# A change to a kernel

A Trainium2 kernel in Tile. Each change is traced through the code before it is run; then its result is given, and at the end why.

## The inputs

From the reference program:

~~~python
kernel_name = 'mk_adj_preln_d4_adj_512_44c83b'
~~~

The reference program's inputs, by name, type and shape:

~~~text
x: float32 [3327, 512]
adj: int32 [3327, 3327]
L0_gnn_W: float32 [512, 512]
L0_gnn_a_src: float32 [8, 64]
L0_gnn_a_dst: float32 [8, 64]
L1_gnn_W: float32 [512, 512]
L1_gnn_a_l: float32 [4, 128]
L1_gnn_a_r: float32 [4, 128]
L2_gnn_W: float32 [512, 512]
L2_gnn_attn: float32 [1024, 1]
L3_gnn_W: float32 [8, 512, 64]
L3_gnn_a: float32 [8, 128]
~~~

## The kernel

This version passes the check below. Parts that the changes do not touch are left out, as marked.

~~~python
# ... lines 1 to 3 stand in the diff
from concourse import mybir
from concourse.ap import dram_disjoint_views
from concourse.masks import make_identity
# ... lines 7 to 12 stand in the diff
AX = mybir.AxisListType
P = 128
SLOPE = 0.2
EPS = 1e-5
TINY = 1e-37
HEADS = [8, 4, 1, 8]
SELF = [True, True, False, False]
ELU = [False, True, True, False]
BANK = 512
KMAX = 40
SEGS = 16
CAPS = [36, 25, 23, 22, 21, 21, 20, 20, 19, 19, 18, 18, 17, 17, 17, 16, 16, 15, 15, 15, 14, 14, 13, 13, 12, 11]
BOOST = 4096.0
# ... lines 26 to 31 stand in the diff
    nc = tc.nc
    N, F = adjT.shape[0], x.shape[1]
    NT = (N + P - 1) // P
    KC = F // P
    NL = len(HEADS)
    HF = F // 2
    def rows(t):
        return min(P, N - t * P)
    def width(blks):
        return len(blks) * P
    def split(n):
        cuts = [(NT * i + n - 1) // n for i in range(n + 1)]
        return [list(range(a, b)) for a, b in zip(cuts, cuts[1:])]
    EARLY = 1
    CHUNKS = [split(2), split(2), split(6), split(2)]
    WMAX = max(len(b) for c in CHUNKS for b in c) * P
    const = ctx.enter_context(tc.tile_pool(name="const", bufs=1))
    wpool = ctx.enter_context(tc.tile_pool(name="wpool", bufs=1))
    vpool = ctx.enter_context(tc.tile_pool(name="vpool", bufs=NT + EARLY))
    cpool = ctx.enter_context(tc.tile_pool(name="cpool", bufs=2))
    xpool = ctx.enter_context(tc.tile_pool(name="xpool", bufs=15))
    apool = ctx.enter_context(tc.tile_pool(name="apool", bufs=3))
    mpool = ctx.enter_context(tc.tile_pool(name="mpool", bufs=4))
    epool = ctx.enter_context(tc.tile_pool(name="epool", bufs=3))
    work = ctx.enter_context(tc.tile_pool(name="work", bufs=2))
    small = ctx.enter_context(tc.tile_pool(name="small", bufs=4))
    dram = ctx.enter_context(tc.tile_pool(name="dram", bufs=1, space=bass.MemoryType.DRAM))
    ps_o = ctx.enter_context(tc.tile_pool(name="ps_o", bufs=5, space=bass.MemoryType.PSUM))
    ps_t = ctx.enter_context(tc.tile_pool(name="ps_t", bufs=1, space=bass.MemoryType.PSUM))
    ps_v = ctx.enter_context(tc.tile_pool(name="ps_v", bufs=1, space=bass.MemoryType.PSUM))
    ident = const.tile([P, P], F32, name="ident")
    make_identity(nc, ident)
# ... lines 64 to 67 left out
    loops_d = [dram.tile([rows(t), NT * P], U8, name=f"loops_{t}") for t in range(NT)]
    plain_d = [dram.tile([rows(t), NT * P], U8, name=f"plain_{t}") for t in range(NT)]
    x_d = [[x[t * P:t * P + rows(t), :] for t in range(NT)]]
    for l in range(1, NL):
        x_d.append([dram.tile([rows(t), F], F32, name=f"x_{l}_{t}") for t in range(NT)])
    x_d.append([out[t * P:t * P + rows(t), :] for t in range(NT)])
    def first_mask(t, blks):
        p, c0, wd = rows(t), blks[0] * P, width(blks)
        a = epool.tile([P, WMAX], I32, name="a", tag="e")
        real = min(N - c0, wd)
        nc.sync.dma_start(a[:p, :real], adjT[t * P:t * P + p, c0:c0 + real])
        m = mpool.tile([P, WMAX], U8, name="m")
# ... lines 80 to 82 left out
        if t in blks:
            d0 = t * P - c0
            dg = work.tile([P, P], U8, name="dg")
            nc.vector.tensor_copy(dg[:p, :p], m[:p, d0:d0 + p])
            loop = work.tile([P, P], F32, name="loop")
            nc.vector.tensor_tensor(loop[:p, :p], a[:p, d0:d0 + p], ident[:p, :p], OP.add)
            nc.vector.tensor_scalar(m[:p, d0:d0 + p], loop[:p, :p], 0.0, None, OP.is_gt)
            nc.sync.dma_start(plain_d[t][:, t * P:t * P + p], dg[:p, :p])
            if d0:
                nc.sync.dma_start(plain_d[t][:, c0:t * P], m[:p, :d0])
            if d0 + p < wd:
                nc.sync.dma_start(plain_d[t][:, t * P + p:c0 + wd], m[:p, d0 + p:wd])
        else:
            nc.sync.dma_start(plain_d[t][:, c0:c0 + wd], m[:p, :wd])
        nc.sync.dma_start(loops_d[t][:, c0:c0 + wd], m[:p, :wd])
        return m
    def load_mask(l, t, blks):
        p, c0, wd = rows(t), blks[0] * P, width(blks)
        m = mpool.tile([P, WMAX], U8, name="m")
        nc.sync.dma_start(m[:p, :wd], (loops_d if SELF[l] else plain_d)[t][:, c0:c0 + wd])
        return m
    class Layer:
        def __init__(self, l):
            self.l, self.H, self.D = l, HEADS[l], F // HEADS[l]
            H, D = self.H, self.D
            self.DV = D + 1 if H > 1 else D
            self.w = wpool.tile([P, KC, 2, HF + 8], F32, name="w")
            for s in range(2):
                nc.scalar.dma_start(self.w[:, :, s, :HF],
                                    ws[l][:, s * HF:(s + 1) * HF].rearrange("(k p) n -> p k n", p=P))
            for s in range(2):
                av = work.tile([P, F], F32, name="av", tag="xn")
                nc.scalar.dma_start(av, bass.AP(tensor=avs[l].tensor, offset=avs[l].offset + s * F,
                                                ap=[[0, P], [1, F]]))
                for k in range(KC):
                    prod = work.tile([P, F], F32, name="prod", tag="y")
                    nc.vector.tensor_mul(prod.rearrange("p (s n) -> p s n", s=2),
                                         self.w[:, k, :, :HF],
                                         av.rearrange("p (s n) -> p s n", s=2))
                    nc.vector.tensor_reduce(self.w[:, k, s, HF:HF + H],
                                            prod.rearrange("p (h d) -> p h d", d=D), AX.X, OP.add)
            self.ab = cpool.tile([P, NT, 2, 8], F32, name="ab")
            nc.gpsimd.memset(self.ab, 0.0)
            self.c = cpool.tile([P, NT, 8], F32, name="c")
            self.hs = cpool.tile([P, NT, KC], F32, name="hs")
            self.aT = dram.tile([NT * H, P], F32, name=f"aT_{l}")
            self.vs = [None] * NT
        def project(self, t, xt):
# ... lines 131 to 135 left out
            ve = small.tile([P, 1], F32, name="ve")
            nc.gpsimd.tensor_scalar_add(ve[:p], mv[:p, 1:2], EPS)
            rstd = small.tile([P, 1], F32, name="rstd")
            nc.gpsimd.tensor_tensor(rstd[:p], ve[:p], minus_half[:p], OP.pow)
            xn = work.tile([P, F], F32, name="xn")
            nc.vector.tensor_scalar(xn[:p], xt[:p], mv[:p, 0:1], rstd[:p], OP.subtract, OP.mult)
            pt = ps_t.tile([P, KC, P], F32, name="pt")
# ... lines 143 to 170 left out
        def targets(self, tiles):
            H = self.H
            n = len(tiles) * H
            flat = work.tile([P, P], F32, name="flat")
            nc.gpsimd.tensor_copy(flat[:, :n].rearrange("p (t h) -> p t h", h=H),
                                  self.ab[:, tiles[0]:tiles[-1] + 1, 0, :H])
            pt = ps_t.tile([P, KC, P], F32, name="pt")
            nc.tensor.transpose(pt[:n, 0, :], flat[:, :n], ident)
            aTs = work.tile([P, P], F32, name="aTs")
            nc.vector.tensor_copy(aTs[:n], pt[:n, 0, :])
            nc.sync.dma_start(self.aT[tiles[0] * H:tiles[0] * H + n, :], aTs[:n])
# ... lines 182 to 199 left out
    def twice(ap, gap):
        return bass.AP(tensor=ap.tensor, offset=ap.offset,
                       ap=[list(ap.ap[0]), [gap, 2], list(ap.ap[-1])])
# ... lines 203 to 210 left out
    def attend(L, blks, heads, per_bank, xs, us, mean, first):
        l, H, D, DV = L.l, L.H, L.D, L.DV
# ... lines 213 to 215 left out
        slots = [every[i:i + per_bank] for i in range(0, len(every), per_bank)]
        po = [ps_o.tile([P, BANK], F32, name="po") for _ in slots]
        where = {hb: (o, i * DV) for o, s in zip(po, slots) for i, hb in enumerate(s)}
        acc = None
        if H == 1:
            acc = work.tile([P, 5 * P], F32, name="acc", bufs=1)
            nc.gpsimd.memset(acc[:, :wd], 0.0)
        for t in range(NT):
            p = rows(t)
            m = first_mask(t, blks) if first else load_mask(l, t, blks)
            for h, arow in zip(heads, arows):
                e = epool.tile([P, WMAX], F32, name="e")
                nc.scalar.activation(e[:p, :wd], arow[:p, :wd], AF.Relu, bias=-1.0,
                                     scale=L.ab[:p, t, 1, h:h + 1])
# ... lines 230 to 249 left out
        for o, slot in zip(po, slots):
            n = len(slot)
            if den1 is not None:
                i0 = slot[0][1] - blks[0]
                den = den1[:, 0, i0:i0 + n]
            else:
                den = o[:, :n * DV].rearrange("p (b d) -> p b d", d=DV)[:, :, D]
# ... lines 257 to 279 left out
    def load_x(l, t):
        xt = xpool.tile([P, F], F32, name="xt")
        nc.sync.dma_start(xt[:rows(t)], x_d[l][t])
        return xt
    L = Layer(0)
    for tiles in CHUNKS[0]:
# ... lines 286 to 288 left out
    for l in range(NL):
        H = L.H
        nxt = Layer(l + 1) if l + 1 < NL else None
        mean = None if SELF[l] else L.mean()
        group = 2 if H == 8 else 1
        per_bank = BANK // L.DV - (1 if H == 8 else 0)
        late = []
        for ci, blks in enumerate(CHUNKS[l]):
            xs = {b: load_x(l, b) for b in blks}
# ... lines 298 to 316 left out
        L = nxt
class Weights:
    def __init__(self, nc, pool, work, l, ws, avs):
        F = ws[l].shape[0]
        HF, KC = F // 2, F // P
        self.l, self.H, self.D = l, HEADS[l], F // HEADS[l]
        self.nc, self.work, self.HF = nc, work, HF
        self.w = pool.tile([P, KC, 2, HF + 8], F32, name="w")
        self.av = pool.tile([P, 2, F], F32, name="av", bufs=1)
        for s in range(2):
            nc.sync.dma_start(self.w[:, :, s, :HF],
                              ws[l][:, s * HF:(s + 1) * HF].rearrange("(k p) n -> p k n", p=P))
            nc.sync.dma_start(self.av[:, s, :], bass.AP(tensor=avs[l].tensor, offset=avs[l].offset + s * F,
                                                        ap=[[0, P], [1, F]]))
        if self.H < 8:
            nc.vector.memset(self.w[:, :, :, HF + self.H:], 0.0)
        self.left = [(s, k) for s in range(2) for k in range(KC)]
    def fold(self):
        if not self.left:
            return
        nc, HF = self.nc, self.HF
        s, k = self.left.pop(0)
        prod = self.work.tile([P, 2 * HF], F32, name="prod", bufs=1)
        nc.vector.tensor_mul(prod.rearrange("p (s n) -> p s n", s=2), self.w[:, k, :, :HF],
                             self.av[:, s, :].rearrange("p (s n) -> p s n", s=2))
        nc.vector.tensor_reduce(self.w[:, k, s, HF:HF + self.H],
                                prod.rearrange("p (h d) -> p h d", d=self.D), AX.X, OP.add)
def centred(nc, xt, small, work):
    st = small.tile([P, nc.vector.BN_STATS_DIM], F32, name="st")
    nc.vector.bn_stats(st, xt)
    mv = small.tile([P, nc.vector.BN_AGGR_DIM], F32, name="mv")
    nc.vector.bn_aggr(mv, st)
    xn = work.tile([P, xt.shape[1]], F32, name="xn")
    nc.vector.tensor_scalar(xn, xt, mv[:, 0:1], None, OP.subtract)
    ve = small.tile([P, 1], F32, name="ve")
    nc.vector.tensor_scalar_add(ve, mv[:, 1:2], EPS)
    return xn, ve
def rooted(nc, ve, small, half=None):
    rstd = small.tile([P, 1], F32, name="rstd")
    if half is not None:
        nc.gpsimd.tensor_tensor(rstd, ve, half, OP.pow)
        return rstd
    hv = small.tile([P, 1], F32, name="hv")
    nc.vector.tensor_scalar(hv, ve, -0.5, None, OP.mult)
    nc.vector.tensor_scalar(rstd.bitcast(I32), ve.bitcast(I32), -0.5, float(0x5F3759DF), OP.mult, OP.add)
    for _ in range(3):
        q = small.tile([P, 1], F32, name="q")
        nc.vector.tensor_scalar(q, rstd, rstd, hv, OP.mult, OP.mult)
        r2 = small.tile([P, 1], F32, name="rstd")
        nc.vector.tensor_scalar(r2, q, 1.5, rstd, OP.add, OP.mult)
        rstd = r2
    return rstd
def turned(nc, xn, ident, ps_t):
    KC = xn.shape[1] // P
    pt = ps_t.tile([P, KC, P], F32, name="pt")
    for k in range(KC):
        nc.tensor.transpose(pt[:, k, :], xn[:, k * P:(k + 1) * P], ident)
    return pt
def cut(nc, pt, work):
# ... lines 376 to 378 left out
def projected(nc, W, hT, ps_v):
    KC = hT.shape[1]
# ... lines 381 to 391 left out
def centred_by_scalar(nc, xt, small, work):
    F = xt.shape[1]
    waste = work.tile([P, F], F32, name="waste", bufs=1)
    sums = small.tile([P, 1], F32, name="sums")
    nc.scalar.activation(waste, xt, AF.Copy, accum_out=sums)
    nm = small.tile([P, 1], F32, name="nm")
    nc.vector.tensor_scalar(nm, sums, -1.0 / F, None, OP.mult)
    xn = work.tile([P, F], F32, name="xn")
    nc.scalar.activation(xn, xt, AF.Identity, bias=nm)
    squares = small.tile([P, 1], F32, name="squares")
    waste = work.tile([P, F], F32, name="waste", bufs=1)
    nc.scalar.activation(waste, xn, AF.Square, accum_out=squares)
    ve = small.tile([P, 1], F32, name="ve")
    nc.vector.tensor_scalar(ve, squares, 1.0 / F, EPS, OP.mult, OP.add)
    return xn, ve
class Slots:
    class Part:
        def __init__(self, pool, name, blocks):
            self.blocks, c = [], 0
            for t0, t1 in blocks:
                k = CAPS[t0]
                self.blocks.append((t0, t1, k, c))
                c += (t1 - t0) * k
            self.columns = c
            self.idx = pool.tile([P, c], I32, name="idx" + name)
            self.twice = pool.tile([P, c], I32, name="twice" + name)
    def __init__(self, pool, NT):
        self.parts = [self.Part(pool, "a", [(18, NT)]), self.Part(pool, "b", [(1, 18), (0, 1)])]
    def __call__(self, t, k, twice=False):
        for p in self.parts:
            for t0, t1, n, c in p.blocks:
                if t0 <= t < t1:
                    at = c + (t - t0) * n + k
                    return (p.twice if twice else p.idx)[:, at:at + 1]
@with_exitstack
def tile_gat_stack(ctx: ExitStack, tc: tile.TileContext, x, adj, adjT, ws, avs, out):
    nc = tc.nc
    NP, F = x.shape
    N = adjT.shape[0]
    NT = NP // P
    SEG = NP // SEGS
    BINS = KMAX + 1
    const = ctx.enter_context(tc.tile_pool(name="const", bufs=1))
    dram = ctx.enter_context(tc.tile_pool(name="dram", bufs=1, space=bass.MemoryType.DRAM))
    tabx = dram.tile([NP + 1, 2 * ROW], F32, name="tabx")
    tabs = [dram.tile([NP + 1, ROW], F32, name=f"tab{i}") for i in range(2)]
    ident = const.tile([P, P], F32, name="ident")
    make_identity(nc, ident)
    half = const.tile([P, 1], F32, name="half")
    nc.gpsimd.memset(half, -0.5)
    slots = Slots(const, NT)
    bad = const.tile([1, 1], I32, name="bad")
    late = ctx.enter_context(tc.tile_pool(name="late", bufs=1))
    L = late.tile([P, NT, KMAX], F32, name="L")
    low = late.tile([P, NT, P], F32, name="low")
    with ExitStack() as c1:
        once = c1.enter_context(tc.tile_pool(name="once", bufs=1))
        wpool = c1.enter_context(tc.tile_pool(name="w0", bufs=1))
        apool = c1.enter_context(tc.tile_pool(name="adj", bufs=3))
        kpool = c1.enter_context(tc.tile_pool(name="key", bufs=3))
        work = c1.enter_context(tc.tile_pool(name="work0", bufs=2))
        small = c1.enter_context(tc.tile_pool(name="small0", bufs=4))
        ps_t = c1.enter_context(tc.tile_pool(name="ps_t0", bufs=1, space=bass.MemoryType.PSUM))
# ... lines 455 to 466 left out
        def counting(n, step, base, channel):
            whole = once.tile([P, n], I32, name=f"whole{n}")
# ... lines 469 to 474 left out
        ahead, boost, bins, one = fixed[:, :P], fixed[:, P:2 * P], fixed[:, 2 * P:2 * P + BINS], fixed[:, 298:299]
        nc.scalar.activation(ahead, counting(P, 1, 0, 0), AF.Copy)
        nc.scalar.activation(boost, ident, AF.Copy, scale=BOOST)
# ... lines 478 to 488 left out
        total = once.tile([P, NT], F32, name="total")
        held = once.tile([P, NT], F32, name="held")
# ... lines 491 to 496 left out
        W = Weights(nc, wpool, work, 0, ws, avs)
        while W.left:
            W.fold()
        for t in range(NT):
# ... lines 501 to 506 left out
            waste = once.tile([P, NP], mybir.dt.bfloat16, name="waste")
# ... lines 508 to 518 left out
            nc.scalar.activation(L[:, t, :], kept, AF.Copy, scale=-1.0, bias=float(NP))
            junk = small.tile([P, BINS], F32, name="junk")
            deg = held[:, t:t + 1]
            nc.vector.scalar_tensor_tensor(junk[:, :KMAX], top, 0.0, one.to_broadcast([P, KMAX]), OP.is_gt,
                                           OP.mult, accum_out=deg)
            nc.vector.tensor_scalar(o[:, t, :], bins, deg, None, OP.is_equal)
            pn = ps_n.tile([P, BANK], F32, name="pn", bufs=1)
            nc.tensor.matmul(pn[:, :BINS], upper, o[:, t, :], start=True, stop=False)
            nc.tensor.matmul(pn[:, :BINS], ident, sofar, start=False, stop=True)
            junk = small.tile([P, BINS], F32, name="junk")
            nc.vector.scalar_tensor_tensor(junk, pn[:, :BINS], 1.0, o[:, t, :], OP.mult, OP.mult,
                                           accum_out=part[:, t:t + 1])
            count = ps_n.tile([P, BANK], F32, name="count", bufs=1)[:, :BINS]
            nc.tensor.matmul(count, ones, o[:, t, :], start=True, stop=False)
            nc.tensor.matmul(count, ident, sofar, start=False, stop=True)
            if t < NT - 1:
                sofar = once.tile([P, BINS], F32, name="sofar", bufs=2)
                nc.scalar.activation(sofar, count, AF.Copy)
            vx = work.tile([P, 2 * ROW], F32, name="vx", bufs=4)
            xt = vx[:, ROW:ROW + F]
            nc.gpsimd.memset(vx[:, ROW + F:], 0.0)
            nc.scalar.dma_start(xt, x[t * P:(t + 1) * P, :])
            xn, ve = centred_by_scalar(nc, xt, small, work)
            pv = projected(nc, W, cut(nc, turned(nc, xn, ident, ps_t), work), ps_v)
            rstd = rooted(nc, ve, small, half)
            nc.scalar.activation(vx[:, :ROW].rearrange("p (s n) -> p s n", s=2), pv[:, :, :ROW // 2], AF.Copy,
                                 scale=rstd)
            nc.sync.dma_start(tabx[t * P:(t + 1) * P, :], vx)
        with tc.manual_schedule(engines={mybir.EngineType.Pool, mybir.EngineType.PE,
                                         mybir.EngineType.DVE, mybir.EngineType.Activation}):
            nc.vector.tensor_scalar(L[:, :, 0], L[:, :, 0], BOOST, None, OP.add)
            nc.vector.tensor_tensor_scan(base[:, 1:], ones[:, :BINS], count, 0.0, OP.mult, OP.add)
            nc.vector.tensor_mul(o, o, base[:, :BINS].unsqueeze(1).to_broadcast([P, NT, BINS]))
            rank = small.tile([P, NT], F32, name="rank", bufs=1)
            nc.vector.tensor_reduce(rank, o, AX.X, OP.add)
            nc.vector.tensor_add(rank, rank, part)
            hi = small.tile([P, NT], F32, name="hi", bufs=1)
            nc.vector.tensor_scalar(hi, rank, 1.0 / P, -(P - 1) / 2.0 / P, OP.mult, OP.add)
            nc.vector.tensor_scalar(hi, hi, ROUND, -ROUND, OP.add, OP.add)
            lo = small.tile([P, NT], F32, name="lo", bufs=1)
            nc.vector.scalar_tensor_tensor(lo, hi, -float(P), rank, OP.mult, OP.add)
            wrong = small.tile([P, 3], F32, name="wrong", bufs=1)
            m1 = small.tile([P, NT], F32, name="m1", bufs=2)
            nc.vector.tensor_tensor(m1, held, total, OP.not_equal)
            nc.vector.tensor_reduce(wrong[:, 0:1], m1, AX.X, OP.add)
            m1 = small.tile([P, NT], F32, name="m1", bufs=2)
            nc.vector.tensor_tensor(m1, own, L[:, :, 0], OP.not_equal)
            nc.vector.tensor_reduce(wrong[:, 1:2], m1, AX.X, OP.add)
            junk = small.tile([P, BINS], F32, name="junk")
            nc.vector.tensor_tensor(junk, base[:, :BINS], limit, OP.is_gt)
            nc.vector.tensor_reduce(wrong[:, 2:3], junk, AX.X, OP.add)
            pn = ps_n.tile([P, BANK], F32, name="pn", bufs=1)
# ... lines 571 to 574 left out
            for i, part_ in enumerate(slots.parts):
                t0, t1 = min(b[0] for b in part_.blocks), max(b[1] for b in part_.blocks)
                high = fixed[:, 304:512] if i == 0 else ps_k.tile([P, BANK], F32, name="high")
                high = high[:, :NT * (t1 - t0)].rearrange("p (t h) -> p t h", h=t1 - t0)
                nc.vector.tensor_tensor(high, ahead[:, t0:t1].unsqueeze(1).to_broadcast([P, NT, t1 - t0]),
                                        hi.unsqueeze(2).to_broadcast([P, NT, t1 - t0]), OP.is_equal)
                n = part_.columns
                if i == 0:
                    (_, _, k, _), = part_.blocks
                    every = once.tile([P, NT, n], F32, name="every")
                    nc.vector.tensor_tensor(every.rearrange("p t (h k) -> p t h k", k=k),
                                            L[:, :, :k].unsqueeze(2).to_broadcast([P, NT, t1 - t0, k]),
                                            high.unsqueeze(3).to_broadcast([P, NT, t1 - t0, k]), OP.mult)
                pi = ps_i.tile([P, BANK], F32, name="pi")
                for t in range(NT):
                    if i == 0:
                        rhs = every[:, t, :]
                        nc.vector.tensor_scalar(low[:, t, :], ahead, lo[:, t:t + 1], None, OP.is_equal)
                    else:
                        rhs = late.tile([P, n], F32, name="rhs", bufs=2)
                        for b0, b1, k, c in part_.blocks:
                            nc.vector.tensor_tensor(
                                rhs[:, c:c + (b1 - b0) * k].rearrange("p (t k) -> p t k", k=k),
                                L[:, t, :k].unsqueeze(1).to_broadcast([P, b1 - b0, k]),
                                high[:, t, b0 - t0:b1 - t0].unsqueeze(2).to_broadcast([P, b1 - b0, k]), OP.mult)
                    nc.tensor.matmul(pi[:, :n], low[:, t, :], rhs, start=(t == 0), stop=(t == NT - 1))
                nc.scalar.activation(part_.idx, pi[:, :n], AF.Copy)
                nc.scalar.activation(part_.twice, pi[:, :n], AF.Copy, scale=2.0)
# ... lines 603 to 611 stand in the diff
    NL = len(HEADS)
    LOOK = 7
# ... lines 614 to 630 stand in the diff
    waiting = []
    def scatter():
        while waiting:
            dst, t, rows = waiting.pop(0)
            nc.gpsimd.indirect_dma_start(out=dst, out_offset=bass.IndirectOffsetOnAxis(ap=slots(t, 0), axis=0),
                                         in_=rows, in_offset=None)
    class Tile:
        def __init__(self, l, t, W):
            self.l, self.t, self.W = l, t, W
            first = GROUP - 1 if l == 0 else GROUP
            self.k0 = [0] + list(range(first, CAPS[t], GROUP))
            self.own = first - 1 if l == 0 else 0
            self.groups = []
        def fetch(self):
            l, t = self.l, self.t
            i = len(self.groups)
            k0 = self.k0[i]
            n = (self.k0 + [CAPS[t]])[i + 1] - k0
            g = gpool.tile([P, GROUP, ROW], F32, name="g")
            for q in range(n):
                if l > 0 and k0 + q == 0:
                    nc.sync.dma_start(g[:, 0, :], own_d[l % 2][t])
                elif l > 0:
                    gather(g[:, q, :], tabs[l % 2], slots(t, k0 + q))
                elif k0 + q == self.own:
                    gather(g[:, q:q + 2, :].rearrange("p q n -> p (q n)"), tabx, slots(t, 0))
                else:
                    gather(g[:, q, :], tabx.rearrange("r (s n) -> (r s) n", s=2),
                           slots(t, k0 + q + (k0 == 0), twice=True))
            self.groups.append((k0, n, g))
        def scored(self, i):
            H = HEADS[self.l]
# ... lines 663 to 672 stand in the diff
            z = small.tile([P, GROUP, 8], F32, name="z")[:, :n, :H]
            nc.vector.tensor_tensor(z, g[:, :n, ROW - 8:ROW - 8 + H],
                                    self.s.unsqueeze(1).to_broadcast([P, n, H]), OP.add)
            nc.vector.scalar_tensor_tensor(z, z, SLOPE, z, OP.mult, OP.max)
            nc.scalar.activation(self.wt[:, k0:k0 + n, :H], z, AF.Exp)
            if self.l == 0 and i == 0:
                nc.scalar.activation(xs[self.t], g[:, n, :F], AF.Copy)
        def group(self, i):
            H, K, wt = HEADS[self.l], CAPS[self.t], self.wt
            D = F // H
            k0, n, g = self.groups[i]
            if H == 1:
                for q in range(n):
                    v = g[:, q, :].rearrange("p (s m) -> p s m", s=2)[:, :, :F // 2]
                    acc = self.acc[(k0 + q) % 2].rearrange("p (s m) -> p s m", s=2)
                    w = wt[:, k0 + q, 0:1]
                    if k0 + q < 2:
                        nc.vector.tensor_scalar(acc, v, w, None, OP.mult)
# ... lines 691 to 697 stand in the diff
                                        v.rearrange("p s (h d) -> p s h d", d=D),
                                        wt[:, k0 + q, :H].rearrange("p (s h) -> p s h", s=2)
                                        .unsqueeze(3).to_broadcast([P, 2, H // 2, D]), OP.mult)
            for q in range(n):
                nc.tensor.matmul(self.po, ident, m[:, q, :], start=(k0 + q == 0), stop=(k0 + q == K - 1))
        def divisors(self):
            H, K = HEADS[self.l], CAPS[self.t]
            den = self.den = small.tile([P, 8], F32, name="den")
            nc.vector.tensor_reduce(den[:, :H], self.wt[:, :K, :H].rearrange("p k h -> p h k"), AX.X, OP.add)
            nc.vector.tensor_scalar_max(den[:, :H], den[:, :H], TINY)
            nc.vector.reciprocal(den[:, :H], den[:, :H])
# ... lines 709 to 718 stand in the diff
            nc.vector.tensor_tensor(y, y, den[:, :H].unsqueeze(2).to_broadcast([P, H, F // H]), OP.mult)
        def bent(self):
            if ELU[self.l]:
                neg = work.tile([P, F], F32, name="neg", bufs=1)
                nc.scalar.activation(neg, self.y, AF.Relu, scale=-1.0)
                self.ex = work.tile([P, F], F32, name="ex", bufs=1)
                nc.scalar.activation(self.ex, neg, AF.Exp, scale=-1.0)
        def added(self):
# ... lines 727 to 741 stand in the diff
        def project(self):
            if self.W is not None:
                self.pv = projected(nc, self.W, self.hT, ps_v)
        def rows(self):
            if self.W is not None:
# ... lines 747 to 796 stand in the diff
    import concourse.bacc as bacc
    from concourse.bass_utils import run_bass_kernel_spmd
    def pair(a, b):
        return np.ascontiguousarray(np.stack([np.asarray(a).reshape(-1), np.asarray(b).reshape(-1)]))
    W0, W3 = np.asarray(L0_gnn_W), np.asarray(L3_gnn_W)
    a2, a3 = np.asarray(L2_gnn_attn), np.asarray(L3_gnn_a)
    F, d3 = W0.shape[1], W3.shape[2]
    N = np.asarray(x).shape[0]
    pad = -N % P
    lists = np.pad(np.asarray(adj), ((0, pad), (0, pad)))
    lists[N:, N:] = np.eye(pad, dtype=lists.dtype)
    arrays = {
        "x": np.pad(np.asarray(x), ((0, pad), (0, 0))),
        "adj": lists,
        "adjT": np.ascontiguousarray(np.asarray(adj).T),
        "w0": np.ascontiguousarray(W0.T),
        "w1": np.asarray(L1_gnn_W),
        "w2": np.asarray(L2_gnn_W),
        "w3": np.ascontiguousarray(W3.transpose(1, 0, 2)).reshape(F, -1),
        "a0": pair(L0_gnn_a_src, L0_gnn_a_dst),
        "a1": pair(L1_gnn_a_l, L1_gnn_a_r),
        "a2": pair(a2[:F], a2[F:]),
        "a3": pair(a3[:, :d3], a3[:, d3:]),
    }
    arrays = {f"in_{k}": np.ascontiguousarray(v) for k, v in arrays.items()}
# ... lines 822 to 825 left out
    with tile.TileContext(nc) as tc:
# ... lines 827 to 830 left out
~~~

## The check

Each version is built for the chip and then run in the instruction-level simulator with its race detector on. The run must end, and the outputs must be finite and agree with the reference within bounds. A version can fail by a data race, a semaphore race, a deadlock, NaN or inf, wrong values, a read of memory that it has not written, or a refusal by the build. The simulator fills memory that was never written with NaN and refuses most reads of bytes that still belong to an earlier tile. Tile gives a tile its slot at its first write; tiles of one tag take their slots in the order in which the code first writes them, while other ready work may be reordered; a deadlock over slots is found when the kernel is built. The race detector takes semaphore waits and drains, with what follows from them, as order. Queue order serves between TensorE's matmuls and transposes, except in the row-tile case below; on another engine it does not order a compute instruction's write after an earlier compute instruction's read, whatever the distance. It also counts as data races, when nothing orders them, two engines on one PSUM bank and 32-partition quadrant, reads included; two matmuls from different row tiles of one tiling mode into one bank and quadrant; and two Pool instructions in which different Q7 cores both read or both write the same 16 partitions, the cores being counted from each operand's start partition. A wait on an engine's compute instruction covers its earlier compute instructions. Most reads of SBUF or PSUM bytes last written under another tensor's name are refused, padding included.

## Change 1, to the kernel above

~~~diff
--- before.py
+++ after.py
@@ -1,3 +1,4 @@
+import itertools
 from contextlib import ExitStack
 import concourse.bass as bass
 import concourse.tile as tile
@@ -7,6 +8,7 @@
 from concourse._compat import with_exitstack
 F32 = mybir.dt.float32
 U8 = mybir.dt.uint8
+BF16 = mybir.dt.bfloat16
 I32 = mybir.dt.int32
 AF = mybir.ActivationFunctionType
 OP = mybir.AluOpType
@@ -26,6 +28,7 @@
 FAR = -30000.0
 ROW = 528
 GROUP = 4
+ND = 9
 ROUND = 1.5 * 2.0 ** 23
 @with_exitstack
 def tile_gat_dense(ctx: ExitStack, tc: tile.TileContext, x, adjT, ws, avs, out):
@@ -603,9 +606,9 @@
     with tc.If(nc.values_load(bad[0:1, 0:1]) > 0) as cond:
         tile_gat_dense(tc, x[:N, :], adjT, ws, avs, out)
     with cond.Else():
-        tile_gat_lists(tc, x, ws, avs, out, ident, slots, tabx, tabs)
+        tile_gat_lists(tc, x, adj, ws, avs, out, ident, half, slots, low, tabx, tabs)
 @with_exitstack
-def tile_gat_lists(ctx: ExitStack, tc: tile.TileContext, x, ws, avs, out, ident, slots, tabx, tabs):
+def tile_gat_lists(ctx: ExitStack, tc: tile.TileContext, x, adj, ws, avs, out, ident, half, slots, low, tabx, tabs):
     nc = tc.nc
     NP, F = x.shape
     NT = NP // P
@@ -614,17 +617,22 @@
     xpool = ctx.enter_context(tc.tile_pool(name="xpool", bufs=1))
     wpool = ctx.enter_context(tc.tile_pool(name="wpool", bufs=2))
     gpool = ctx.enter_context(tc.tile_pool(name="gpool", bufs=LOOK))
-    mpool = ctx.enter_context(tc.tile_pool(name="mpool", bufs=3))
     spool = ctx.enter_context(tc.tile_pool(name="spool", bufs=2))
     work = ctx.enter_context(tc.tile_pool(name="work", bufs=2))
     small = ctx.enter_context(tc.tile_pool(name="small", bufs=4))
     dram = ctx.enter_context(tc.tile_pool(name="dram", bufs=1, space=bass.MemoryType.DRAM))
-    ps_o = ctx.enter_context(tc.tile_pool(name="ps_o", bufs=4, space=bass.MemoryType.PSUM))
-    ps_t = ctx.enter_context(tc.tile_pool(name="ps_t", bufs=2, space=bass.MemoryType.PSUM))
     ps_v = ctx.enter_context(tc.tile_pool(name="ps_v", bufs=1, space=bass.MemoryType.PSUM))
     xs = [xpool.tile([P, F], F32, name=f"x{t}") for t in range(NT)]
     own_d = [[dram.tile([P, ROW], F32, name=f"own{i}_{t}") for t in range(NT)] for i in range(2)]
     tabs_v = [dram_disjoint_views(t[:, :], NT) for t in tabs]
+    wide = 3 * P
+    masks = [dram.tile([NT, P, wide], U8, name=f"mask{p}") for p in range(ND // 3)]
+    ident_b = spool.tile([P, P], BF16, name="ident_b", bufs=1)
+    nc.scalar.activation(ident_b, ident, AF.Copy)
+    one = spool.tile([P, 1], F32, name="one", bufs=1)
+    nc.vector.memset(one, 1.0)
+    odd = spool.tile([P, ND], I32, name="odd", bufs=1)
+    low = low.rearrange("p t n -> p (t n)")
     def gather(out_, table, which):
         nc.gpsimd.indirect_dma_start(out=out_, out_offset=None, in_=table,
                                      in_offset=bass.IndirectOffsetOnAxis(ap=which, axis=0))
@@ -663,10 +671,10 @@
             k0, n, g = self.groups[i]
             if i == 0:
                 if H > 1:
-                    self.po = ps_o.tile([P, BANK], F32, name="bank")
+                    self.po, pw = [pools["o"].tile([P, BANK], F32, name="bank") for _ in range(2)]
                 else:
-                    self.acc = [ps_o.tile([P, BANK], F32, name="bank") for _ in range(2)]
-                pw = ps_o.tile([P, BANK], F32, name="bank") if H > 1 else spool.tile([P, KMAX * 8 + 8], F32, name="pw")
+                    self.acc = [pools["o"].tile([P, BANK], F32, name="bank") for _ in range(2)]
+                    pw = spool.tile([P, KMAX * 8 + 8], F32, name="pw")
                 self.wt = pw[:, :KMAX * 8].rearrange("p (k h) -> p k h", h=8)
                 self.s = pw[:, KMAX * 8:KMAX * 8 + H]
                 nc.vector.tensor_copy(self.s, g[:, self.own, F // 2:F // 2 + H])
@@ -691,7 +699,7 @@
                     else:
                         nc.vector.scalar_tensor_tensor(acc, v, w, acc, OP.mult, OP.add)
                 return
-            m = mpool.tile([P, GROUP, F], F32, name="m")
+            m = pools["m"].tile([P, GROUP, F], F32, name="m")
             for q in range(n):
                 v = g[:, q, :].rearrange("p (s m) -> p s m", s=2)[:, :, :F // 2]
                 nc.vector.tensor_tensor(m[:, q, :].rearrange("p (s h d) -> p s h d", s=2, d=D),
@@ -709,10 +717,10 @@
         def means(self):
             H, den = HEADS[self.l], self.den
             if H == 1:
-                self.y = self.acc[0]
+                self.y = next(ys)
                 rest = work.tile([P, F], F32, name="rest", tag="neg", bufs=1)
                 nc.vector.tensor_scalar(rest, self.acc[1], den[:, 0:1], None, OP.mult)
-                nc.vector.scalar_tensor_tensor(self.y, self.y, den[:, 0:1], rest, OP.mult, OP.add)
+                nc.vector.scalar_tensor_tensor(self.y, self.acc[0], den[:, 0:1], rest, OP.mult, OP.add)
                 return
             self.y = self.po
             y = self.y.rearrange("p (h d) -> p h d", h=H)
@@ -727,15 +735,29 @@
             y, xt = self.y, xs[self.t]
             if ELU[self.l]:
                 nc.vector.scalar_tensor_tensor(y, self.ex, -1.0, y, OP.add, OP.max)
-            nc.vector.tensor_add(xt, xt, y)
             if self.W is None:
+                nc.vector.tensor_add(xt, xt, y)
                 waiting.append((out_v[self.t], self.t, xt))
-            else:
-                self.xn, ve = centred(nc, xt, small, work)
-                self.rstd = rooted(nc, ve, small)
+                return
+            total = small.tile([P, 1], F32, name="total")
+            nc.vector.scalar_tensor_tensor(xt, y, 1.0, xt, OP.mult, OP.add, accum_out=total)
+            self.nm = small.tile([P, 1], F32, name="nm")
+            nc.vector.tensor_scalar(self.nm, total, -1.0 / F, None, OP.mult)
+        def centre(self):
+            if self.W is not None:
+                self.xn = work.tile([P, F], F32, name="xn")
+                nc.scalar.activation(self.xn, xs[self.t], AF.Identity, bias=self.nm)
+                waste = work.tile([P, F], BF16, name="waste", bufs=1)
+                self.squares = small.tile([P, 1], F32, name="squares")
+                nc.scalar.activation(waste, self.xn, AF.Square, accum_out=self.squares)
+        def root(self):
+            if self.W is not None:
+                ve = small.tile([P, 1], F32, name="ve")
+                nc.vector.tensor_scalar(ve, self.squares, 1.0 / F, EPS, OP.mult, OP.add)
+                self.rstd = rooted(nc, ve, small, half if HEADS[self.l] == 1 else None)
         def turn(self):
             if self.W is not None:
-                self.pt = turned(nc, self.xn, ident, ps_t)
+                self.pt = turned(nc, self.xn, ident, pools["t"])
         def cut(self):
             if self.W is not None:
                 self.hT = cut(nc, self.pt, work)
@@ -747,50 +769,191 @@
                 v = scaled(nc, self.pv, self.rstd, work)
                 nc.sync.dma_start(own_d[(self.l + 1) % 2][self.t], v)
                 waiting.append((tabs_v[(self.l + 1) % 2][self.t], self.t, v))
+        def ends(self, s):
+            b = s + 1 if ELU[self.l] else s
+            for d, place, piece in [(s + 1, "scored", self.bent), (b, "last", self.added),
+                                    (b + 1, "scored", self.centre), (b + 1, "last", self.root),
+                                    (b + 2, "first", self.turn), (b + 3, "scored", self.cut),
+                                    (b + 3, "last", self.project), (b + 5, "scored", self.rows),
+                                    (b + 5, "last", scatter)]:
+                later(d, place, piece)
+        def finish(self, s):
+            a = s if HEADS[self.l] == 1 else s + 2
+            later(s, "last", self.divisors)
+            later(a, "last", self.means)
+            self.ends(a)
+    class Mask:
+        def __init__(self, t, side):
+            self.t, self.side, self.k0 = t, side, [0]
+        def fetch(self):
+            n = NP // 2
+            g = gpool.tile([P, GROUP, ROW], F32, name="g")
+            self.a = g.rearrange("p q n -> p (q n)")[:, :n].bitcast(I32)
+            if self.side:
+                nc.scalar.activation(odd[:, self.t:self.t + 1], slots(self.t, 0, twice=True), AF.Copy, bias=1.0)
+            gather(self.a, adj.rearrange("r (s n) -> (r s) n", s=2),
+                   odd[:, self.t:self.t + 1] if self.side else slots(self.t, 0, twice=True))
+        def scored(self, i):
+            pass
+        def group(self, i):
+            n = NP // 2
+            m = pools["m"].tile([P, GROUP, F], F32, name="m").rearrange("p q n -> p (q n)")
+            self.m, self.u = m.bitcast(BF16)[:, :n], m.bitcast(U8)[:, 4 * F * 2:4 * F * 2 + n]
+            nc.scalar.activation(self.m, self.a, AF.Copy)
+        def turn(self, c0, c1):
+            def piece():
+                self.pt = pools["t"].tile([P, 8 * P], BF16, name="pt")
+                for c in range(c0, c1):
+                    nc.tensor.transpose(self.pt[:, (c - c0) * P:(c - c0 + 1) * P], self.m[:, c * P:(c + 1) * P], ident_b)
+            return piece
+        def keep(self, c0, c1):
+            def piece():
+                u = self.u[:, c0 * P:c1 * P]
+                nc.scalar.activation(u, self.pt[:, :(c1 - c0) * P], AF.Copy)
+                p, q = divmod(self.t, 3)
+                j = self.side * NT // 2
+                nc.sync.dma_start(masks[p][j + c0:j + c1, :, q * P:(q + 1) * P].rearrange("j p c -> p j c"),
+                                  u.rearrange("p (j c) -> p j c", c=P))
+            return piece
+        def finish(self, s):
+            for i, (c0, c1) in enumerate([(0, 7), (7, NT // 2)]):
+                later(s + 1 + i, "first", self.turn(c0, c1))
+                later(s + 1 + i, "scored", self.keep(c0, c1))
+    class Whole(Tile):
+        def means(self):
+            self.y = low[:, self.t % 3 * F:(self.t % 3 + 1) * F]
+            nc.vector.tensor_scalar(self.y, self.po, self.den, None, OP.mult)
+    class Wholes:
+        def __init__(self, l, W):
+            self.l, self.tiles = l, [Whole(l, t, W) for t in range(ND)]
+            self.s = pools["e"].tile([P, ND], F32, name="s", bufs=1)
+            for t in range(ND):
+                nc.sync.dma_start(self.s[:, t:t + 1], own_d[l % 2][t][:, F // 2:F // 2 + 1])
+            self.b, self.c, self.mc = [pools["e"].tile([P, NT], F32, name=n, bufs=1) for n in ("b", "c", "mc")]
+            self.v, self.e, self.mk = {}, {}, {}
+        def targets(self, p):
+            pa = pools["t"].tile([P, F // P, P], F32, name="pt")
+            for q in range(3):
+                nc.tensor.matmul(pa[:, q, :], self.s[:, 3 * p + q:3 * p + q + 1].to_broadcast([P, P]), ident,
+                                 start=True, stop=True)
+            self.a = low[:, 5 * F + p % 2 * wide:5 * F + (p % 2 + 1) * wide]
+            nc.scalar.activation(self.a, pa[:, :3, :], AF.Exp, scale=1.0 - SLOPE)
+        def load(self, p, j):
+            v = self.v[p, j] = pools["e"].tile([P, ROW], F32, name="ve", bufs=4)
+            nc.sync.dma_start(v, tabs[self.l % 2][j * P:(j + 1) * P, :])
+            mk = self.mk[p, j] = pools["e"].tile([P, wide], U8, name="mk", bufs=3)
+            nc.sync.dma_start(mk, masks[p][j])
+        def weights(self, p, j):
+            b, c, mc = [t[:, j:j + 1] for t in (self.b, self.c, self.mc)]
+            if p == 0:
+                d = self.v[p, j][:, ROW - 8:ROW - 7]
+                nc.scalar.activation(b, d, AF.Exp)
+                nc.scalar.activation(c, d, AF.Exp, scale=SLOPE)
+                nc.scalar.activation(mc, c, AF.Copy, scale=-1.0)
+            self.r = pools["e"].tile([P, wide], F32, name="r", bufs=3)
+            nc.scalar.activation(self.r, self.a, AF.Relu, scale=b, bias=mc)
+        def masked(self, p, j):
+            e = self.e[p, j] = pools["e"].tile([P, wide], F32, name="em", bufs=4)
+            nc.vector.scalar_tensor_tensor(e, self.r, self.c[:, j:j + 1], self.mk.pop((p, j)), OP.add, OP.mult)
+            if j == 0:
+                self.sums = pools["e"].tile([P, wide], F32, name="sums", bufs=2)
+                nc.vector.tensor_copy(self.sums, e)
+            else:
+                nc.vector.tensor_add(self.sums, self.sums, e)
+        def products(self, p, j):
+            e, v = self.e.pop((p, j)), self.v.pop((p, j))
+            for q in range(3):
+                tl = self.tiles[3 * p + q]
+                if j == 0:
+                    tl.po = pools["w"].tile([P, BANK], F32, name="whole")
+                nc.tensor.matmul(tl.po.rearrange("p (s m) -> p s m", s=2), e[:, q * P:(q + 1) * P],
+                                 v.rearrange("p (s m) -> p s m", s=2)[:, :, :F // 2],
+                                 start=(j == 0), stop=(j == NT - 1))
+        def divisors(self, p):
+            self.pd = pools["t"].tile([P, F // P, P], F32, name="pt")
+            for q in range(3):
+                nc.tensor.matmul(self.pd[:, 0, q:q + 1], self.sums[:, q * P:(q + 1) * P], one, start=True, stop=True)
+        def means(self, p):
+            den = small.tile([P, 3], F32, name="den3")
+            nc.vector.reciprocal(den, self.pd[:, 0, :3])
+            for q in range(3):
+                tl = self.tiles[3 * p + q]
+                tl.den = den[:, q:q + 1]
+                tl.means()
+        def place(self, n):
+            per = n // (ND // 3)
+            later(-1, "first", lambda: self.targets(0))
+            for p in range(ND // 3):
+                s0 = p * per
+                if p > 0:
+                    later(s0 - 2, "first", lambda p=p: self.targets(p))
+                for j in range(NT):
+                    s = s0 + j * (per - 2) // NT
+                    later(max(s - 2, -1), "first", lambda p=p, j=j: self.load(p, j))
+                    later(s, "scored", lambda p=p, j=j: (self.weights(p, j), self.masked(p, j)))
+                    later(s + 1, "first", lambda p=p, j=j: self.products(p, j))
+                later(s + 1, "first", lambda p=p: self.divisors(p))
+                later(s + 2, "last", lambda p=p: self.means(p))
+                for q in range(3):
+                    self.tiles[3 * p + q].ends(s + 2 + q)
+    at = {}
+    def later(s, place, piece):
+        at.setdefault((s, place), []).append(piece)
     out_v = dram_disjoint_views(out, NT)
     ctx.enter_context(tc.manual_schedule(engines={mybir.EngineType.Pool, mybir.EngineType.PE,
                                                   mybir.EngineType.DVE, mybir.EngineType.Activation}))
     order = list(reversed(range(NT)))
+    ys = itertools.cycle([low[:, 3 * F:4 * F], low[:, 4 * F:5 * F]])
     W = None
     following = Weights(nc, wpool, work, 1, ws, avs)
     for l in range(NL):
         W, following = following, None
-        tiles = [Tile(l, t, W) for t in order]
-        steps = [(tl, i) for tl in tiles for i in range(len(tl.k0))]
-        at = {}
-        fetched = 0
-        for s in range(-1, len(steps) + 9):
-            def do(place):
-                for piece in at.pop((s, place), []):
-                    piece()
-            while fetched < min(len(steps), s + LOOK):
-                steps[fetched][0].fetch()
-                fetched += 1
-            do("first")
-            if s + 1 < len(steps):
-                steps[s + 1][0].scored(steps[s + 1][1])
-            do("scored")
-            if 0 <= s < len(steps):
-                tl, i = steps[s]
-                tl.group(i)
-                if i == len(tl.k0) - 1:
-                    a = 1 if HEADS[l] == 1 else 2
-                    b = a + 1 if ELU[l] else a
-                    for d, place, piece in [(0, "last", tl.divisors), (a, "last", tl.means),
-                                            (a + 1, "scored", tl.bent), (b, "last", tl.added),
-                                            (b + 1, "first", tl.turn), (b + 2, "scored", tl.cut),
-                                            (b + 2, "last", tl.project), (b + 4, "scored", tl.rows),
-                                            (b + 4, "last", scatter)]:
-                        at.setdefault((s + d, place), []).append(piece)
-            do("last")
-            if s == 16 and l + 2 < NL:
-                following = Weights(nc, wpool, work, l + 2, ws, avs)
-            if l == 0 and s in (0, 1, 2):
-                for _ in range(3):
-                    W.fold()
-            if s >= 24 and s % 4 == 0 and following is not None:
-                following.fold()
-        scatter()
+        with ExitStack() as c2:
+            def pool(name, bufs, **kw):
+                return c2.enter_context(tc.tile_pool(name=f"{name}{l}", bufs=bufs, **kw))
+            psum = dict(space=bass.MemoryType.PSUM)
+            whole = HEADS[l] == 1
+            pools = {"o": pool("ps_o", 2 if whole else 4, **psum), "t": pool("ps_t", 1 if whole else 2, **psum)}
+            if whole:
+                pools.update(w=pool("ps_w", 3, **psum), e=pool("epool", 1))
+                wholes = Wholes(l, W)
+            else:
+                pools.update(m=pool("mpool", 3))
+            tiles = [Tile(l, t, W) for t in order if not whole or t >= ND]
+            steps = [(tl, i) for tl in tiles for i in range(len(tl.k0))]
+            if l == 0:
+                for i, (t, side) in enumerate(itertools.product(range(ND), range(2))):
+                    steps.insert(12 + 7 * i, (Mask(t, side), 0))
+            if whole:
+                wholes.place(len(steps) - 6)
+            at_end = len(steps) + 12
+            fetched = 0
+            for s in range(-1, at_end):
+                def do(place):
+                    for piece in at.pop((s, place), []):
+                        piece()
+                while fetched < min(len(steps), s + LOOK):
+                    steps[fetched][0].fetch()
+                    fetched += 1
+                do("first")
+                if s + 1 < len(steps):
+                    steps[s + 1][0].scored(steps[s + 1][1])
+                do("scored")
+                if 0 <= s < len(steps):
+                    tl, i = steps[s]
+                    tl.group(i)
+                    if i == len(tl.k0) - 1:
+                        tl.finish(s)
+                do("last")
+                if s == 16 and l + 2 < NL:
+                    following = Weights(nc, wpool, work, l + 2, ws, avs)
+                if l == 0 and s in (0, 1, 2):
+                    for _ in range(3):
+                        W.fold()
+                if s >= 24 and s % 4 == 0 and following is not None:
+                    following.fold()
+            scatter()
+            assert not at
 def kernel(x, adj, L0_gnn_W, L0_gnn_a_src, L0_gnn_a_dst, L1_gnn_W, L1_gnn_a_l, L1_gnn_a_r, L2_gnn_W,
            L2_gnn_attn, L3_gnn_W, L3_gnn_a):
     import numpy as np
~~~

### Trace

1. The diff, in order.
   - Imports and constants: itertools, BF16, ND=9.
   - Signature: `tile_gat_lists` now receives adj, half and low.
   - Pools: mpool, ps_o and ps_t become per-layer pools. With one head, "o" has 2 banks, "t" 1 and "w" 3; otherwise "o" has 4 and "t" 2.
   - New buffers: DRAM `masks`, then ident_b, one, odd, and low as flat scratch.
   - `scored`, `group`, `means`: buffers come from `pools`; y goes to low by `ys`.
   - `added`, `centre`, `root`: the mean moves to DVE accum_out and the squares to ACT; rows comes one step later, counted from `added`.
   - `Mask`: gathers adjacency halves, transposes in bf16 and stores U8.
   - `Whole`, `Wholes`: nine dense tiles for layer 2, with tags pt, whole, ve, mk, r, em and sums.
   - Main loop: mask steps are inserted, `wholes.place` is called, and `assert not at` is added.

2. Sizes. CAPS has 26 entries and `fixed[:, 304:512]` holds 208 = 26*8 columns, so NT=26 and NP=3328. ROW=528 with halves of 264 gives F=512. low has 3328 floats. y takes 0..1535, `ys` 1536..2559, and `self.a` 2560..2943 and 2944..3327. The last range ends exactly at the tile's end.

3. Mask buffers. `n = NP // 2` = 1664. g holds 2112 words, so `self.a` fits. m has 8192 bytes: the bf16 part takes 0..3327 and the U8 part 4096..5759, with no overlap. `self.side * NT // 2` is 0 or 13. Chunks 0..6 and 7..12 fill 13 blocks a side, so every byte of masks[0..2] is written for t=0..8. Seven bf16 transposes use 1792 of 2048 bytes of a bank. odd is written by ACT at [t] before its gather. These close.

4. Are the formulas equal? Dividing exp(leaky(s+d)) by exp(0.2s) gives max(exp(0.8s)exp(d), exp(0.2d)). The code forms Relu(a*b - c) + c, with a = exp(0.8s), b = exp(d) and c = exp(0.2d). It matches, and column `ROW - 8` is d, as in `scored`.

5. PSUM count. Taking pv as two banks (its allocation is left out), ordinary layers use 4+2+2 = 8 and layer 2 uses 2+1+3+2 = 8. It fits.

6. SBUF sum, bytes per partition.
   - const about 5224, late 21160, xpool 53248
   - wpool 16896+4096, gpool 59136, spool about 2976
   - work about 21696, small about 1800, mpool 24576

   The total is about 210808 against about 212,800. Layer 2's epool is 8448+1152+4608+6144+3072+448 = 23872, below mpool. Some allocations are left out, so this stays an estimate; the printed lines show no overflow.

7. Layer 2's step counts. Tiles 25..9 with first=4 take ceil(CAP/4) steps: 3, 3, nine times 4, six times 5, so 72. `wholes.place(len(steps) - 6)` gets 66, and per=22. For p=0, j=25: s = 25*20//26 = 19. The same j lies at 41 for p=1 and at 63 for p=2.

8. em slots. At most two j fall on one step. Products of step s stand at s+1 "first", so at most four em tiles are live, and there are four buffers. For ve, v[j-4] is consumed by products before weights(0, j) needs its slot. Both hold while PE is not held up for long.

9. rstd with 4 buffers. It lives from b+1 "last" to b+5 "scored". The p=0 whole tiles occupy 23–27, 24–28 and 25–29, and tile 20 (finish at 21) occupies 23–27: four live, four slots. For p=1 and p=2 the maximum is also four. In layers 1 and earlier, Newton's intermediate tiles free their slots as they go. No fault here.

10. Tag pt has one slot in layer 2: `"t": pool("ps_t", 1 if whole else 2, **psum)`. Its users are `targets`, `divisors` and `turned`, all named pt. Can one allocation wait on a release that stands behind it?
   - `later(s + 1, "first", lambda p=p: self.divisors(p))` with s=19 is at (20, "first"), registered in the p=0 trip.
   - `later(s0 - 2, "first", lambda p=p: self.targets(p))` with p=1, s0=22 is also at (20, "first"), registered in the p=1 trip, hence after divisors(0).
   - `means(0)` is at (21, "last"); its `nc.vector.reciprocal(den, self.pd[:, 0, :3])` is the read of pd.

11. Code order from there.
   - Step 20 "first": PE writes pd into the single pt slot. Then targets(1) wants pa in that slot, so its first matmul must wait for the reciprocal at 21 "last". ACT's next instruction is `nc.scalar.activation(self.a, pa[:, :3, :], AF.Exp, ...)`, which waits for those matmuls.
   - Step 20 `scored`, for step 21: DVE forms z, and ACT is to run `nc.scalar.activation(self.wt[:, k0:k0 + n, :H], z, AF.Exp)`. On ACT it stands behind the activation from targets(1).
   - Step 21 `group`: index 21 is the last group of tile 20. DVE runs `scalar_tensor_tensor(acc, v, w, acc, ...)` with w from `wt`, so it needs that Exp.
   - Step 21 "last": DVE reaches the reciprocal only after this group.

12. Does a reordering open the ring? `tc.manual_schedule` names Pool, PE, DVE and Activation, which are all the engines in the ring, so they keep the written order. The Trainium skill's PSUM page calls the ScalarE and VectorE queues strict FIFO. The ring is PE targets(1) → DVE reciprocal → DVE group(21) → ACT Exp of step 21 → ACT Exp of targets(1) → PE targets(1). A second pt slot would be needed for pa, and the pool has one. The earlier pt of targets(0) is read at step -1 and is free, so it gives no way out.

13. Does it depend on a fine count? For per=22 the last j is at per-3, divisors at per-2 and targets(1) at s0-2 = per-2, the same step. The coincidence recurs at 42 for p=2, with means(1) at 43 "last".

14. Remaining places. Two turns one step apart (24 and 25) also share the one pt slot, but cut at 25 "scored" depends only on earlier PE work, so that wait resolves. The `added`, `centre` and `root` pieces write nm, squares and ve before they are read. `at_end` = len+12 = 84 covers the latest piece, 71+6 = 77, so the assertion holds.

15. Weighing. Mask data, formulas and scratch ranges hold. The one fault found is the slot ring on pt in layer 2, certain on every schedule that keeps the written engine order, and met when the kernel is built. The forecast is a deadlock.

Verdict before the run: it deadlocks (chance of passing: 7 in 100).

### Result

The version deadlocked.

~~~text
DeadlockException: Deadlock detected!
Tile mk_40471 (needed by I-40472, InstDMACopy from kernel.py::845) is waiting for a slot of tag 'mk' (without tag= or offset=, a tile's tag is its name) of pool 'epool2' (bufs=3); all of that tag's slots are held by mk_40387, mk_40391, mk_40421.
Tile pt_40380 (needed by I-40381, InstMatmult from kernel.py::837) is waiting for a slot of tag 'pt' (without tag= or offset=, a tile's tag is its name) of pool 'ps_t2' (bufs=1); all of that tag's slots are held by pt_40376.
Tile ve_40529 (needed by I-40530, InstDMACopy from kernel.py::843) is waiting for a slot of tag 've' (without tag= or offset=, a tile's tag is its name) of pool 'epool2' (bufs=4); all of that tag's slots are held by ve_40385, ve_40389, ve_40419, ve_40469.
Tile g_40456 (needed by I-40459, InstDMACopy from kernel.py::637) is waiting for a slot of tag 'g' (without tag= or offset=, a tile's tag is its name) of pool 'gpool' (bufs=7); all of that tag's slots are held by g_40126, g_40171, g_40218, g_40277, g_40318, g_40362, g_40406.
If the tiles on a line above must be live at the same time, raise bufs= for their tag or give some of them another tag.
  line 989, in kernel: with tile.TileContext(nc) as tc:
~~~

## Trying a fix

Steps 10 to 12 found this ring: in `ps_t2` with bufs=1, likely `divisors(0)` holds pt_40376 and `targets(1)` needs pt_40380, for I-40481's counterpart I-40381. The mk, ve and g waits follow. The reciprocal must follow its matmuls directly, since PSUM has no spare bank.

~~~diff
--- before.py
+++ after.py
@@ -874,10 +874,10 @@
             for q in range(3):
                 nc.tensor.matmul(self.pd[:, 0, q:q + 1], self.sums[:, q * P:(q + 1) * P], one, start=True, stop=True)
+            self.den = small.tile([P, 3], F32, name="den3")
+            nc.vector.reciprocal(self.den, self.pd[:, 0, :3])
         def means(self, p):
-            den = small.tile([P, 3], F32, name="den3")
-            nc.vector.reciprocal(den, self.pd[:, 0, :3])
             for q in range(3):
                 tl = self.tiles[3 * p + q]
-                tl.den = den[:, q:q + 1]
+                tl.den = self.den[:, q:q + 1]
                 tl.means()
         def place(self, n):
~~~

The reciprocal now precedes `targets(1)` in code, so the slot is freed by earlier work; the turn that tile 21 places at step 20 gains too, as its cut at 21 came before the old reciprocal. No space is added: den3 lives one step longer in four slots. Paired turns at 24 and 69 still lean on the left-out `cut`, `projected` and `scaled`; counted with likely two-slot work buffers they resolve. Later faults may still be hidden. Chance of passing: 77 in 100.

The patched version passed the check.

The pass confirms that reading `pd` at once cures the fault; the patched version was not run on a chip. DVE now waits for those matmuls at the same place, so the slack before `means` is given up. "I-40481's counterpart" is false: the message's line on `pt` names I-40381, and no I-40481 is printed. "Must follow its matmuls directly" is too strong: the read need only precede what waits on `targets(1)`. "No spare bank" and the "two-slot work buffers" guess at left-out lines.

## Why change 1 failed

With one slot and a fixed engine order, a tile's last read may not stand behind anything that waits on the slot's next user. The rule comes from the one-slot pool and `manual_schedule`. Before the change, the list kernel's printed lines use `ps_t` only for `turned`, with two slots, and each turn is followed by its `cut`; `targets` and the `divisors` of `Wholes` were not there.

On a chip. The build stops while the instructions are being ordered, so no program exists and nothing reaches a chip.

The trace in hindsight. The forecast of a deadlock was right, and steps 10 to 12 decided it. Step 12's "A second pt slot would be needed for pa" holds for the order as written. The patched version passes with one slot, because it changes that order: `pd` is read before `targets(1)`.

Two steps are incomplete. Step 10 leaves out the turn of tile 21, a third `pt` user at (20, "first"). Step 14 names one turn at 24 where there are two, those of tile 20 and of the first whole tile. The counts of 72 steps, `per` 22, last j at 19, 41 and 63, and four live `rstd` tiles recount correctly.

Step 5 rests on a guess about the banks of `pv`, step 6 on an estimate with left-out allocations. The patched version keeps the turns at 24 and 25 on one slot and builds, which bears out step 14 on that wait. Its pass also supports steps 3, 4 and 9 within the check's bounds.

To carry over. When a new pipeline stage shares a one-slot tag, in PSUM or SBUF, under a fixed engine order, list the tag's users by step and place. For each adjacent pair, follow the first user's last read back through its engine's queue to see whether anything there waits on the second user, directly or through another engine's queue.
